# Grouped convolution with attention-weighted per-sample channel mixing and bias

A Trainium2 kernel in raw Bass, and a series of changes to it. Each change is traced through the code, then its result is given.

A prologue turns the conditioning vectors into softmax weights, builds three per-sample matrix tables from them, and derives the bias table `beta`. The main work is 32 steps (`NQ`) of four samples. In each, the tensor engine runs the Toeplitz convolution into four PSUM banks (two in steps 0 to 2), composes the tables into one mixing matrix per sample and applies it through `mix_ps`. The sync engine loads `x_sb`, moves `conv_sb` into `y_sb` and stores `out_sb`; the scalar and vector engines make most of the high and low float32r parts and drain PSUM; the Pool engine copies table entries into the operands of the composition and makes `x_lo` for steps 1 and 2. Most buffers alternate by step parity, and counting semaphores such as `conv_out`, `mix_done`, `out_act` and `stored` order the engines; the last steps of the sync, scalar and vector engines are peeled from their loops.

## The inputs

The reference program's inputs, by name, type and shape:

~~~text
x: float32 [128, 64, 1024]
cond_128: float32 [128, 128]
fside_S_0: float32 [64]
L0_cond_weight: float32 [64, 16, 9]
L0_cond_c_weight: float32 [64, 128]
L1_cond_W0: float32 [128, 128]
L1_cond_b0: float32 [128]
L1_cond_W1: float32 [128, 128]
L1_cond_b1: float32 [128]
L1_cond_W2: float32 [128, 8]
L1_cond_b2: float32 [8]
L1_cond_weight: float32 [8, 64, 64, 1]
L1_cond_bias_k: float32 [8, 64]
L2_cond_W0: float32 [128, 128]
L2_cond_b0: float32 [128]
L2_cond_W1: float32 [128, 128]
L2_cond_b1: float32 [128]
L2_cond_W2: float32 [128, 8]
L2_cond_b2: float32 [8]
L2_cond_weight: float32 [8, 64, 64, 1]
L2_cond_bias_k: float32 [8, 64]
L3_cond_W0: float32 [128, 128]
L3_cond_b0: float32 [128]
L3_cond_W1: float32 [128, 128]
L3_cond_b1: float32 [128]
L3_cond_W2: float32 [128, 8]
L3_cond_b2: float32 [8]
L3_cond_weight: float32 [8, 64, 64, 1]
L3_cond_bias_k: float32 [8, 64]
~~~

## The kernel

This version passes the check below.

~~~python
from contextlib import ExitStack
import numpy as np
import concourse.bass as bass
from concourse import mybir
F32 = mybir.dt.float32
F32R = mybir.dt.float32r
ALU = mybir.AluOpType
ACT = mybir.ActivationFunctionType
AX_X = mybir.AxisListType.X
B, C, L = 128, 64, 1024
G, CG = 4, 16
TAPS, PAD = 9, 4
PH = 8
J = L // PH
QP = PH // 2
JX = J + 1
S = 4
NQ = B // S
PR = S // 2
D = 128
K = 8
KR = K + 1
PARTS = 3
NL = 3
N = S * J
NH = C // 2
NG = 4
TG = NH // NG
NTAB = NL * TG
BIAS_TURNS = (6, 13)
BIAS_PRODUCTS = (2, 9, 15)
CONV_AFTER = {5: (0, 0), 6: (0, 1), 7: (0, 2), 8: (0, 3), 11: (1, 0), 12: (1, 1), 14: (1, 2), 15: (1, 3), 19: (2, 0), 21: (2, 1)}
SPLIT_AT = {2: 1, 11: 2, 18: 3}
POOL_LOW = (1, 2)
ACT_ALONE = (0, 1)
DVE_ALONE = (2, 3)
YHIGH_AT = 17
YLOW_AT = 19
RS = 4
CH = 4
CW = NH * 2 * C // CH
NET = dict(cond=B, w0=NL * D, b01=2 * NL, cw=C, fcol=1, w1=NL * D, w2=NL * K)
FIRST = NET["cond"] + NET["w0"] + NET["b01"]
KEPT = dict(ident=128, parity=2)
ROW = dict(frow=C, b2=NL * K)
TOEP = dict(toep=2 * G * 128, eye_tap=2 * 128)
def columns(tile, widths):
    out, at = {}, 0
    for name, n in widths.items():
        out[name] = tile[:, at:at + n]
        at += n
    return out
def cond_resid_kernel(nc, x_h, net_h, kept_h, row_h, toep_h, mixrow_h, mats_h, out_h):
    with ExitStack() as ctx:
        def sb(name, shape, dt=F32):
            return ctx.enter_context(nc.sbuf_tensor(name, shape, dt))
        def sem(name):
            return ctx.enter_context(nc.semaphore(name))
        bank = [ctx.enter_context(nc.psum_tensor(f"bank{i}", [128, 512], F32)) for i in range(8)]
        conv_ps, mix_ps = bank[0:4], bank[4:6]
        pair_ps, comp_ps = bank[6], bank[7]
        hid1_bank, hid2_bank = (bank[4], bank[6], bank[7]), bank[1:4]
        t_bank = (bank[4], bank[6], bank[7], bank[2], bank[3])
        TB = len(t_bank)
        table = [sb(f"table{n}", [128, B // 2, C]) for n in range(NL)]
        early = columns(table[2][:].rearrange("p b c -> p (b c)"), dict(net=sum(NET.values()), mixrow=NL * K * C))
        net = early["net"]
        mixrow = early["mixrow"][0:C + 1].rearrange("p (n m) -> p n m", n=NL)
        kept = sb("kept", [128, sum(KEPT.values())])
        row = sb("row", [1, sum(ROW.values())])
        part = columns(net, NET)
        cond, cw = part["cond"], part["cw"]
        ident, parity = columns(kept, KEPT).values()
        w0, w1, w2 = (part[n].rearrange("p (n m) -> p n m", n=NL) for n in ("w0", "w1", "w2"))
        b01 = part["b01"].rearrange("p (t n) -> p t n", t=2)
        fcol = part["fcol"][0:C, :]
        frow, b2 = columns(row, ROW).values()
        toep_hi = sb("toep_hi", [128, 2, G, 128], F32R)
        toep_lo = sb("toep_lo", [128, 2, G, 128], F32R)
        ybuf = sb("ybuf", [128, 2, 3, S * QP * J], F32R)
        mrow = ybuf[:, 1, 1:3].rearrange("p t f -> p (t f)")
        ones = sb("ones", [1, B])
        top = sb("top", [B, NL])
        expo = sb("expo", [B, NL, K])
        total = sb("total", [B, NL])
        recip = sb("recip", [B, NL])
        att = sb("att", [B, NL, K])
        mix_f = sb("mix_f", [128, S * G, 2, CG])
        att_pad = mix_f[:].rearrange("b a r o -> b (a r o)")[:, 0:NL * (128 + RS * KR)].bitcast(F32R)
        att_parts = att_pad.rearrange("b (n z) -> b n z", n=NL)[:, :, 0:RS * KR].rearrange(
            "b n (k t) -> b n k t", t=RS)
        att_t = sb("att_t", [128, NL, B], F32R)
        vrow = sb("vrow", [B, C])
        vcol = sb("vcol", [C + 1, B])
        vdup = sb("vdup", [B, G, 2, CG])
        beta = sb("beta", [128, B])
        x_sb = sb("x_sb", [128, 2, G, S, JX])
        x_hi = sb("x_hi", [128, 2, G, S, JX], F32R)
        x_lo = sb("x_lo", [128, 2, G, S, JX], F32R)
        conv_sb = sb("conv_sb", [128, 2, G, N])
        out_sb = sb("out_sb", [128, 2, S, QP * J])
        y_sb, y_hi, y_lo = (ybuf[:, :, t].rearrange("p r (h s j) -> p r h s j", h=QP, s=S) for t in range(3))
        y_sb = y_sb.bitcast(F32)
        mats = x_sb[:, 1].rearrange("p g s j -> p (g s j)")[:, 0:CW]
        mats_hi = conv_sb[:, 1].rearrange("p g n -> p (g n)")[:, 0:CW].bitcast(F32R)
        mats_lo = out_sb[:, 0].rearrange("p s n -> p (s n)")[:, 0:CW].bitcast(F32R)
        vadd = out_sb[:, 0].rearrange("p s n -> p (s n)")[:, CW:CW + C]
        second = columns(out_sb[:, 1].rearrange("p s n -> p (s n)"), dict(TOEP, hid1=NL * B, hid2=NL * B))
        toep, eye_tap = second["toep"], second["eye_tap"]
        toep_all = out_sb[:, 1].rearrange("p s n -> p (s n)")[:, 0:sum(TOEP.values())]
        hid1, hid2 = (second[n].rearrange("p (n b) -> p n b", n=NL) for n in ("hid1", "hid2"))
        a1_pair = sb("a1_pair", [128, 2, PR, C])
        a2_diag = sb("a2_diag", [128, 2, PR, 2 * C])
        a3_diag = sb("a3_diag", [128, 2, PR, 2 * C])
        a21_dup = sb("a21_dup", [128, 2, PR, 2, CG, G])
        mix_hi = sb("mix_hi", [128, 2, S, 128], F32R)
        mix_lo = sb("mix_lo", [128, 2, S, 128], F32R)
        net0_in, net_in, kept_in, toep_in, mats_in, mixrow_in, tab_in = (
            sem(n) for n in ("net0_in", "net_in", "kept_in", "toep_in", "mats_in", "mixrow_in", "tab_in"))
        mrow_zero = sem("mrow_zero")
        mats_hi_set, mats_lo_set, parts_zero, parts_set = (
            sem(n) for n in ("mats_hi_set", "mats_lo_set", "parts_zero", "parts_set"))
        x_in = [sem("x_in0"), sem("x_in1")]
        stored = [sem("stored0"), sem("stored1")]
        ones_set, toep_set, zeros_set = sem("ones_set"), sem("toep_set"), sem("zeros_set")
        hid1_ps, hid1_set, hid2_ps, hid2_set = sem("hid1_ps"), sem("hid1_set"), sem("hid2_ps"), sem("hid2_set")
        c0_ps, c0_set = sem("c0_ps"), sem("c0_set")
        logit_ps, centred, exp_set, att_set = sem("logit_ps"), sem("centred"), sem("exp_set"), sem("att_set")
        softmax_chain, bias_chain = sem("softmax_chain"), sem("bias_chain")
        att_t_ps, att_t_set = sem("att_t_ps"), sem("att_t_set")
        prod_ps, vrow_set, vcol_ps, vcol_set = sem("prod_ps"), sem("vrow_set"), sem("vcol_ps"), sem("vcol_set")
        tab_ps, tab_act, tab_dve = sem("tab_ps"), sem("tab_act"), sem("tab_dve")
        toep_hi_set, toep_lo_set = sem("toep_hi_set"), sem("toep_lo_set")
        xhi_set, xlo_set, conv_done, conv_out = (sem(n) for n in ("xhi_set", "xlo_set", "conv_done", "conv_out"))
        moved = [sem("moved0"), sem("moved1")]
        yhi_set, ylo_set, a3_in = sem("yhi_set"), sem("ylo_set"), sem("a3_in")
        pair_in, a21_ps, a21_set, comp_done = sem("pair_in"), sem("a21_ps"), sem("a21_set"), sem("comp_done")
        mixf_set, mixhi_set, mixlo_set = sem("mixf_set"), sem("mixhi_set"), sem("mixlo_set")
        mix_done, out_act, out_dve = sem("mix_done"), sem("out_act"), sem("out_dve")
        def act_halves(t):
            return () if t in DVE_ALONE else (0, 1) if t in ACT_ALONE else (0,)
        def dve_halves(t):
            return () if t in ACT_ALONE else (0, 1) if t in DVE_ALONE else (1,)
        def act_banks(t):
            return sum(bool(act_halves(u)) for u in range(t))
        def dve_banks(t):
            return sum(bool(dve_halves(u)) for u in range(t))
        PEEL = 4
        def wait(eng, s, value):
            if not isinstance(value, int) or value > 0:
                eng.wait_ge(s, value)
        block = ctx.enter_context(nc.Block())
        @block.sync
        def _(sp):
            def load(q, par):
                sp.dma_start(x_sb[:, par].rearrange("p g s j -> p (g s j)"),
                             x_h[bass.ds(q * 128, 128), :]).then_inc(x_in[par], 16)
            def store(q, par):
                sp.wait_ge(out_dve, q + 1)
                sp.wait_ge(out_act, 3 * q + 3)
                sp.dma_start(out_h[bass.ds(q * 128, 128), :],
                             out_sb[:, par].rearrange("p s n -> p (s n)")).then_inc(stored[par], 16)
            def move(q, par, g):
                if g == 0:
                    wait(sp, ylo_set, q - 1)
                sp.wait_ge(conv_out, 4 * q + g + 1)
                sp.dma_start(y_sb[g::G, par].rearrange("p h s j -> p h (s j)"),
                             conv_sb[:, par, g, :]).then_inc(moved[par], 16)
            sp.dma_start(net[:, 0:FIRST], net_h[:, 0:FIRST]).then_inc(net0_in, 16)
            sp.dma_start(net[:, FIRST:], net_h[:, FIRST:]).then_inc(net_in, 16)
            sp.dma_start(row[:], row_h).then_inc(net_in, 16)
            sp.dma_start(mats, mats_h).then_inc(mats_in, 16)
            sp.dma_start(kept[:], kept_h).then_inc(kept_in, 16)
            sp.dma_start(toep_all, toep_h).then_inc(toep_in, 16)
            load(0, 0)
            sp.wait_ge(mrow_zero, 2)
            for i, (src, ready) in enumerate(((mats_hi, mats_hi_set), (mats_hi, mats_hi_set), (mats_lo, mats_lo_set))):
                sp.wait_ge(ready, 1)
                sp.dma_start(mrow[i::RS].rearrange("k (c n) -> k c n", c=CH).bitcast(F32),
                             src.bitcast(F32)).then_inc(tab_in, 16)
            sp.dma_start(mixrow, mixrow_h).then_inc(mixrow_in, 16)
            load(1, 1)
            sp.wait_ge(xhi_set, 1)
            sp.wait_ge(xlo_set, 1)
            load(2, 0)
            sp.wait_ge(tab_in, 16 * PARTS)
            for g in range(G):
                move(0, 0, g)
            def step(q, par):
                if not isinstance(q, int) or q + 2 < NQ:
                    sp.wait_ge(xhi_set, q + 1)
                    sp.wait_ge(xlo_set, q + 1)
                    load(q + 2, par)
                move(q, par, 0)
                if not isinstance(q, int) or q >= 3:
                    store(q - 3, 1 - par)
                for g in range(1, G):
                    move(q, par, g)
            for q in range(1, PEEL):
                step(q, q % 2)
            with sp.Fori(PEEL // 2, NQ // 2 - 1) as it:
                step(2 * it, 0)
                step(2 * it + 1, 1)
            step(NQ - 2, 0)
            step(NQ - 1, 1)
            for q in range(NQ - 3, NQ - 1):
                store(q, q % 2)
            for h in range(2):
                sp.wait_ge(out_act, 3 * (NQ - 1) + h + 1)
                sp.wait_ge(out_dve, NQ + h)
                rows = slice((NQ - 1) * 128, NQ * 128)
                sp.dma_start(out_h[rows, h * 2 * QP * J:(h + 1) * 2 * QP * J],
                             out_sb[:, 1, 2 * h:2 * h + 2].rearrange("p s n -> p (s n)")).then_inc(stored[1], 16)
            sp.wait_ge(stored[0], 16 * (NQ // 2))
            sp.wait_ge(stored[1], 16 * (NQ // 2 + 1))
        @block.gpsimd
        def _(pool):
            nc.gpsimd.memset(ones[:], 1.0).then_inc(ones_set, 1)
            nc.gpsimd.memset(vcol[:], 1.0).then_inc(ones_set, 1)
            nc.gpsimd.memset(mrow[:, 2 * CW:].bitcast(F32), 0.0).then_inc(mrow_zero, 1)
            nc.gpsimd.memset(att_pad.bitcast(F32), 0.0).then_inc(parts_zero, 1)
            pool.wait_ge(parts_zero, 1)
            nc.gpsimd.memset(att_parts[:, :, K:KR, 0:PARTS:2].bitcast(F32), 1.0).then_inc(parts_zero, 1)
            nc.gpsimd.memset(a2_diag[:], 0.0).then_inc(zeros_set, 1)
            nc.gpsimd.memset(a3_diag[:], 0.0).then_inc(zeros_set, 1)
            pool.wait_ge(zeros_set, 2)
            pool.wait_ge(toep_in, 16)
            taps = toep.rearrange("p (d g m) -> p d g m", d=2, g=G)
            eyes = eye_tap.rearrange("p (d o m) -> p d o m", d=2, o=1)
            nc.gpsimd.tensor_tensor(taps, taps, eyes.to_broadcast([128, 2, G, 128]), ALU.add).then_inc(toep_set, 1)
            def lower_mats(q, par):
                wait(pool, a21_ps, q - 1)
                wait(pool, a3_in, 2 * q if not isinstance(q, int) or q > 1 else 0)
                here = bass.ds(PR * q, PR)
                wait(pool, pair_in, 3 * q)
                nc.gpsimd.tensor_copy(a1_pair[:, par], table[0][:, here, :]).then_inc(pair_in, 1)
                for h in range(2):
                    rows = slice(C * h, C * h + C)
                    pool.wait_ge(pair_in, 3 * q + h + 1)
                    nc.gpsimd.tensor_copy(a2_diag[rows, par, :, C * h:C * h + C],
                                          table[1][rows, here, :]).then_inc(pair_in, 1)
            def upper_mats(q, par):
                wait(pool, comp_done, q - 1)
                pool.wait_ge(pair_in, 3 * q + 3)
                here = bass.ds(PR * q, PR)
                for h in range(2):
                    rows = slice(C * h, C * h + C)
                    wait(pool, a3_in, 2 * q + h)
                    nc.gpsimd.tensor_copy(a3_diag[rows, par, :, C * h:C * h + C],
                                          table[2][rows, here, :]).then_inc(a3_in, 1)
            def tables_full(t):
                pool.wait_ge(tab_act, act_banks(t))
                pool.wait_ge(tab_dve, dve_banks(t))
            for q in POOL_LOW:
                par = q % 2
                pool.wait_ge(xhi_set, q + 1)
                wait(pool, conv_done, 4 * q - 4)
                pool.wait_ge(xlo_set, q)
                nc.gpsimd.tensor_tensor(x_lo[:, par].rearrange("p g s j -> p (g s j)"),
                                        x_sb[:, par].rearrange("p g s j -> p (g s j)"),
                                        x_hi[:, par].rearrange("p g s j -> p (g s j)").bitcast(F32),
                                        ALU.subtract).then_inc(xlo_set, 1)
            tables_full(2 * TG)
            lower_mats(0, 0)
            lower_mats(1, 1)
            pool.wait_ge(pair_in, 6)
            tables_full(NTAB)
            upper_mats(0, 0)
            upper_mats(1, 1)
            def step(q, par):
                lower_mats(q, par)
                upper_mats(q, par)
            for q in range(2, PEEL):
                step(q, q % 2)
            with pool.Fori(PEEL // 2, NQ // 2) as it:
                step(2 * it, 0)
                step(2 * it + 1, 1)
        @block.tensor
        def _(pe):
            mm = nc.tensor.matmul
            def conv(q, par, g, banks=G):
                if g == 0:
                    pe.wait_ge(xhi_set, q + 1)
                    pe.wait_ge(xlo_set, q + 1)
                wait(pe, conv_out, 4 * q + g + 1 - banks)
                o = conv_ps[g % banks][:, :].rearrange("p (s j) -> p s j", s=S)
                for i, (w, v) in enumerate(((toep_hi, x_hi), (toep_lo, x_hi), (toep_hi, x_lo))):
                    for d in range(2):
                        last = mm(o, w[:, d, g, :], v[:, par, g, :, d:d + J], start=i + d == 0, stop=i + d == 3)
                last.then_inc(conv_done, 1)
            def compose_lower(q, par):
                pe.wait_ge(pair_in, 3 * q + 3)
                wait(pe, a21_set, 2 * q)
                for pr in range(PR):
                    last = mm(pair_ps[:, C * pr:C * pr + C], a2_diag[:, par, pr, :], a1_pair[:, par, pr, :],
                              start=True, stop=True)
                last.then_inc(a21_ps, 1)
            def compose_upper(q, par):
                pe.wait_ge(a21_set, 2 * q + 2)
                pe.wait_ge(a3_in, 2 * q + 2)
                wait(pe, mixf_set, 2 * q)
                for pr in range(PR):
                    last = mm(comp_ps[:, 128 * pr:128 * pr + 128],
                              a21_dup[:, par, pr].rearrange("p r i g -> p (r i g)"), a3_diag[:, par, pr, :],
                              start=True, stop=True)
                last.then_inc(comp_done, 1)
            def mix(q, par, s):
                if s == 0:
                    pe.wait_ge(yhi_set, q + 1)
                    pe.wait_ge(ylo_set, q + 1)
                    pe.wait_ge(mixlo_set, q + 1)
                if isinstance(q, int) and q == NQ - 1 and s == S // 2:
                    pe.wait_ge(yhi_set, NQ + 1)
                    pe.wait_ge(ylo_set, NQ + 1)
                if s == 3:
                    pe.wait_ge(out_dve, q + 1)
                else:
                    wait(pe, out_act, 3 * q + s - 1)
                m_hi, m_lo = mix_hi[:, par, s, :], mix_lo[:, par, s, :]
                v_hi, v_lo = y_hi[:, par, :, s, :], y_lo[:, par, :, s, :]
                o = mix_ps[s % 2][:, :].rearrange("p (h j) -> p h j", h=QP)
                mm(o, m_hi, v_hi, start=True, stop=False)
                mm(o, m_lo, v_hi, start=False, stop=False)
                mm(o, m_hi, v_lo, start=False, stop=True).then_inc(mix_done, 1)
            pe.wait_ge(net0_in, 16)
            for n in range(NL):
                mm(hid1_bank[n][:, 0:B], w0[:, n, :], cond, start=True, stop=True).then_inc(hid1_ps, 1)
            pe.wait_ge(net_in, 32)
            for n in range(NL):
                pe.wait_ge(hid1_set, n + 1)
                mm(hid2_bank[n][:, 0:B], w1[:, n, :], hid1[:, n, :], start=True, stop=True).then_inc(hid2_ps, 1)
            pe.wait_ge(ones_set, 2)
            logits = bank[4][:, 0:NL * K]
            mm(logits, ones[:], b2, start=True, stop=False)
            for n in range(NL):
                pe.wait_ge(hid2_set, n + 1)
                mm(logits[:, K * n:K * n + K], hid2[:, n, :], w2[:, n, :], start=False,
                   stop=n == NL - 1).then_inc(logit_ps, 1)
            mm(bank[5][:, 0:C], cond, cw, start=True, stop=False)
            mm(bank[5][:, 0:C], ones[:], frow, start=False, stop=True).then_inc(c0_ps, 1)
            mm(bank[6][0:C, 0:B], cw, cond, start=True, stop=True).then_inc(c0_ps, 1)
            def bias_products(n):
                if n == 0:
                    pe.wait_ge(mixrow_in, 16)
                    pe.wait_ge(c0_set, 2)
                else:
                    pe.wait_ge(vcol_set, n)
                mm(bank[5][:, :], vcol[:], mixrow[:, n, :], start=True, stop=True).then_inc(prod_ps, 1)
            def bias_turn(n):
                pe.wait_ge(vrow_set, n + 1)
                nc.tensor.transpose(bank[5][0:C, 0:B], vrow[:], ident).then_inc(vcol_ps, 1)
            pe.wait_ge(parts_set, 2)
            pe.wait_ge(kept_in, 16)
            for n in range(NL):
                last = nc.tensor.transpose(bank[7][:, B * n:B * n + B], att_pad[:, 128 * n:128 * n + 128].bitcast(F32),
                                           ident)
            last.then_inc(att_t_ps, 1)
            pe.wait_ge(att_t_set, 1)
            pe.wait_ge(tab_in, 16 * PARTS)
            pe.wait_ge(c0_set, 2)
            for t in range(NTAB):
                n, c = divmod(t, TG)
                if t >= TB:
                    pe.wait_ge(tab_act, act_banks(t - TB + 1))
                    pe.wait_ge(tab_dve, dve_banks(t - TB + 1))
                for i in range(NG):
                    at = 2 * C * (NG * c + i)
                    last = mm(t_bank[t % TB][:, B * i:B * i + B], mrow[:, at:at + 2 * C], att_t[:, n, :],
                              start=True, stop=True)
                last.then_inc(tab_ps, 1)
                if t in CONV_AFTER:
                    q, g = CONV_AFTER[t]
                    if (q, g) == (0, 0):
                        pe.wait_ge(toep_hi_set, 1)
                        pe.wait_ge(toep_lo_set, 1)
                    conv(q, q % 2, g, banks=2)
                if t in BIAS_PRODUCTS:
                    bias_products(BIAS_PRODUCTS.index(t))
                if t in BIAS_TURNS:
                    bias_turn(BIAS_TURNS.index(t))
            pe.wait_ge(vrow_set, NL)
            nc.tensor.transpose(bank[5][:, 0:B], vdup[:].rearrange("b g r o -> b (g r o)"),
                                ident).then_inc(vcol_ps, 1)
            conv(2, 0, 2, banks=2)
            pe.wait_ge(tab_act, act_banks(NTAB))
            pe.wait_ge(tab_dve, dve_banks(NTAB))
            compose_lower(0, 0)
            conv(2, 0, 3, banks=2)
            compose_upper(0, 0)
            compose_lower(1, 1)
            pe.wait_ge(conv_out, 12)
            conv(3, 1, 0)
            mix(0, 0, 0)
            pe.wait_ge(vcol_set, NL)
            mix(0, 0, 1)
            compose_upper(1, 1)
            mix(0, 0, 2)
            mix(0, 0, 3)
            conv(3, 1, 1)
            def step(q, par, done=0):
                for g in range(G):
                    if g >= done:
                        conv(q, par, g)
                    if g == 0:
                        compose_lower(q - 1, 1 - par)
                    mix(q - 2, par, g)
                    if g == 1:
                        compose_upper(q - 1, 1 - par)
            step(3, 1, done=2)
            with pe.Fori(PEEL // 2, NQ // 2) as it:
                step(2 * it, 0)
                step(2 * it + 1, 1)
            compose_lower(NQ - 1, 1)
            for s in range(S // 2):
                mix(NQ - 2, 0, s)
            compose_upper(NQ - 1, 1)
            for s in range(S // 2, S):
                mix(NQ - 2, 0, s)
            for s in range(S):
                mix(NQ - 1, 1, s)
        @block.scalar
        def _(act):
            def x_high(q, it, par):
                act.wait_ge(x_in[par], 16 * it + 16)
                wait(act, conv_done, 4 * q - 4)
                nc.scalar.activation(x_hi[:, par].rearrange("p g s j -> p (g s j)"),
                                     x_sb[:, par].rearrange("p g s j -> p (g s j)"), ACT.Copy).then_inc(xhi_set, 1)
            def conv_copy(q, it, par, g, banks=G):
                act.wait_ge(conv_done, 4 * q + g + 1)
                if g == 0:
                    wait(act, moved[par], 16 * G * it)
                nc.scalar.activation(conv_sb[:, par, g, :], conv_ps[g % banks][:, :], ACT.Copy).then_inc(conv_out, 1)
            def y_high(q, it, par):
                act.wait_ge(moved[par], 16 * G * it + 16 * G)
                if par == 1:
                    act.wait_ge(tab_ps, NTAB)
                nc.scalar.activation(y_hi[:, par].rearrange("p h s j -> p (h s j)"),
                                     y_sb[:, par].rearrange("p h s j -> p (h s j)"), ACT.Copy).then_inc(yhi_set, 1)
            def a21_copy(q, par):
                act.wait_ge(a21_ps, q + 1)
                wait(act, comp_done, q - 1)
                for pr in range(PR):
                    src = pair_ps[:, C * pr:C * pr + C].rearrange("p (o g i) -> p o i g", g=G, o=1)
                    nc.scalar.activation(a21_dup[:, par, pr], src.to_broadcast([128, 2, CG, G]),
                                         ACT.Copy).then_inc(a21_set, 1)
            def mix_high(q, par):
                act.wait_ge(mixf_set, 2 * q + 2)
                nc.scalar.activation(mix_hi[:, par].rearrange("p s n -> p (s n)"),
                                     mix_f[:].rearrange("p a r o -> p (a r o)"), ACT.Copy).then_inc(mixhi_set, 1)
            def finish(q, it, par, s):
                act.wait_ge(mix_done, 4 * q + s + 1)
                if s == 0:
                    wait(act, stored[par], 16 * it)
                nc.scalar.activation(out_sb[:, par, s, :], mix_ps[s % 2][:, :], ACT.Identity,
                                     bias=beta[:, bass.ds(S * q + s, 1)]).then_inc(out_act, 1)
            for n in range(NL):
                act.wait_ge(hid1_ps, n + 1)
                if n == 0:
                    act.wait_ge(net0_in, 16)
                nc.scalar.activation(hid1[:, n, :], hid1_bank[n][:, 0:B], ACT.Gelu,
                                     bias=b01[:, 0, n:n + 1]).then_inc(hid1_set, 1)
            for n in range(NL):
                act.wait_ge(hid2_ps, n + 1)
                nc.scalar.activation(hid2[:, n, :], hid2_bank[n][:, 0:B], ACT.Gelu,
                                     bias=b01[:, 1, n:n + 1]).then_inc(hid2_set, 1)
            act.wait_ge(centred, 1)
            nc.scalar.activation(expo[:], expo[:], ACT.Exp).then_inc(exp_set, 1)
            act.wait_ge(toep_set, 1)
            nc.scalar.activation(toep_hi[:].rearrange("p d g m -> p (d g m)"), toep,
                                 ACT.Copy).then_inc(toep_hi_set, 1)
            x_high(0, 0, 0)
            def table_bank(t):
                n, c = divmod(t, TG)
                act.wait_ge(tab_ps, t + 1)
                for half in act_halves(t):
                    src = t_bank[t % TB][C * half:C * half + C, :].rearrange("m (i p h) -> m p i h", i=NG, h=2)
                    at = NH * half + NG * c
                    for h in range(2):
                        last = nc.scalar.activation(table[n][C * h:C * h + C, :, at:at + NG],
                                                    src[:, :, :, h], ACT.Copy)
                    if half == act_halves(t)[-1]:
                        last.then_inc(tab_act, 1)
            for t in range(NTAB):
                table_bank(t)
                if t - 1 in CONV_AFTER:
                    q, g = CONV_AFTER[t - 1]
                    conv_copy(q, q // 2, q % 2, g, banks=2)
                if t == YHIGH_AT:
                    y_high(0, 0, 0)
                if t in SPLIT_AT:
                    q = SPLIT_AT[t]
                    x_high(q, q // 2, q % 2)
                if t - 1 in BIAS_TURNS:
                    act.wait_ge(vcol_ps, BIAS_TURNS.index(t - 1) + 1)
                    nc.scalar.activation(vcol[0:C, :], bank[5][0:C, 0:B], ACT.Copy).then_inc(vcol_set, 1)
            conv_copy(2, 1, 0, 2, banks=2)
            a21_copy(0, 0)
            y_high(1, 0, 1)
            conv_copy(2, 1, 0, 3, banks=2)
            act.wait_ge(vcol_ps, NL)
            nc.scalar.activation(beta[:], bank[5][:, 0:B], ACT.Copy).then_inc(vcol_set, 1)
            a21_copy(1, 1)
            mix_high(0, 0)
            conv_copy(3, 1, 1, 0)
            act.wait_ge(vcol_set, NL)
            finish(0, 0, 0, 0)
            x_high(4, 2, 0)
            mix_high(1, 1)
            finish(0, 0, 0, 2)
            def step(q, it, par, it_next, done=0):
                if not done and (not isinstance(q, int) or q + 1 < NQ):
                    x_high(q + 1, it_next, 1 - par)
                finish(q - 3, 0, 1 - par, 3)
                if not done:
                    conv_copy(q, it, par, 0)
                a21_copy(q - 1, 1 - par)
                finish(q - 2, it - 1, par, 0)
                conv_copy(q, it, par, 1)
                conv_copy(q, it, par, 2)
                mix_high(q - 1, 1 - par)
                finish(q - 2, it - 1, par, 2)
                conv_copy(q, it, par, 3)
            step(3, 1, 1, 2, done=1)
            with act.Fori(PEEL // 2, NQ // 2 - 1) as it:
                step(2 * it, it, 0, it)
                step(2 * it + 1, it, 1, it + 1)
            step(NQ - 2, NQ // 2 - 1, 0, NQ // 2 - 1)
            step(NQ - 1, NQ // 2 - 1, 1, NQ // 2)
            finish(NQ - 3, 0, 1, 3)
            a21_copy(NQ - 1, 1)
            finish(NQ - 2, NQ // 2 - 1, 0, 0)
            mix_high(NQ - 1, 1)
            act.wait_ge(moved[1], 16 * G * (NQ // 2))
            act.wait_ge(mix_done, 4 * (NQ - 2))
            for h in range(2):
                nc.scalar.activation(y_hi[:, 1, :, 2 * h:2 * h + 2, :], y_sb[:, 1, :, 2 * h:2 * h + 2, :],
                                     ACT.Copy).then_inc(yhi_set, 1)
            finish(NQ - 2, NQ // 2 - 1, 0, 2)
            finish(NQ - 2, NQ // 2 - 1, 0, 3)
            finish(NQ - 1, NQ // 2 - 1, 1, 0)
            finish(NQ - 1, NQ // 2 - 1, 1, 2)
        @block.vector
        def _(dve):
            def x_low(q, par):
                dve.wait_ge(xhi_set, q + 1)
                wait(dve, conv_done, 4 * q - 4)
                nc.vector.tensor_tensor(x_lo[:, par].rearrange("p g s j -> p (g s j)"),
                                        x_sb[:, par].rearrange("p g s j -> p (g s j)"),
                                        x_hi[:, par].rearrange("p g s j -> p (g s j)").bitcast(F32),
                                        ALU.subtract).then_inc(xlo_set, 1)
            def y_high(q, it, par):
                dve.wait_ge(moved[par], 16 * G * it + 16 * G)
                wait(dve, mix_done, 4 * q - 4)
                v, hi = (t[:, par].rearrange("p h s j -> p (h s j)") for t in (y_sb, y_hi))
                nc.vector.tensor_copy(hi, v).then_inc(yhi_set, 1)
            def y_low(q, par):
                dve.wait_ge(yhi_set, q + 1)
                v, hi, lo = (t[:, par].rearrange("p h s j -> p (h s j)") for t in (y_sb, y_hi, y_lo))
                nc.vector.tensor_tensor(lo, v, hi.bitcast(F32), ALU.subtract).then_inc(ylo_set, 1)
            def mix_full(q):
                dve.wait_ge(comp_done, q + 1)
                src = comp_ps[:, 0:S * C].rearrange("p (a o) -> p a o", o=CG)
                for r in range(2):
                    nc.vector.tensor_scalar(mix_f[:, :, r, :], src, parity[:, r:r + 1], None,
                                            ALU.mult).then_inc(mixf_set, 1)
            def mix_low(q, par):
                dve.wait_ge(mixhi_set, q + 1)
                nc.vector.tensor_tensor(mix_lo[:, par].rearrange("p s n -> p (s n)"),
                                        mix_f[:].rearrange("p a r o -> p (a r o)"),
                                        mix_hi[:, par].rearrange("p s n -> p (s n)").bitcast(F32),
                                        ALU.subtract).then_inc(mixlo_set, 1)
            def finish(q, it, par, s):
                dve.wait_ge(mix_done, 4 * q + s + 1)
                if s == 1:
                    wait(dve, stored[par], 16 * it)
                nc.vector.tensor_scalar(out_sb[:, par, s, :], mix_ps[s % 2][:, :],
                                        beta[:, bass.ds(S * q + s, 1)], None, ALU.add).then_inc(out_dve, 1)
            def bias_sum(n):
                dve.wait_ge(prod_ps, n + 1)
                if n == 0:
                    dve.wait_ge(c0_set, 2)
                terms = mix_f[:].rearrange("b g r i -> b (g r i)").rearrange("b (k c) -> b k c", k=K)
                nc.vector.tensor_tensor(terms, bank[5][:, :].rearrange("b (k c) -> b k c", k=K),
                                        att[:, n, :].unsqueeze(2).to_broadcast([B, K, C]),
                                        ALU.mult).then_inc(bias_chain, 1)
                dve.wait_ge(bias_chain, 3 * n + 1)
                nc.vector.tensor_reduce(vadd, terms.rearrange("b k c -> b c k"), AX_X,
                                        ALU.add).then_inc(bias_chain, 1)
                dve.wait_ge(bias_chain, 3 * n + 2)
                nc.vector.tensor_tensor(vrow[:], vrow[:], vadd, ALU.add).then_inc(bias_chain, 1)
                dve.wait_ge(bias_chain, 3 * n + 3)
                if n < NL - 1:
                    nc.vector.tensor_copy(top[:, 0:1], vrow[:, 0:1]).then_inc(vrow_set, 1)
                else:
                    src = vrow[:].rearrange("b (g o i) -> b g o i", g=G, o=1)
                    nc.vector.tensor_copy(vdup[:], src.to_broadcast([B, G, 2, CG])).then_inc(vrow_set, 1)
            nc.vector.memset(mrow[:, 0:2 * CW].bitcast(F32), 0.0).then_inc(mrow_zero, 1)
            dve.wait_ge(mats_in, 16)
            nc.vector.tensor_copy(mats_hi, mats).then_inc(mats_hi_set, 1)
            dve.wait_ge(mats_hi_set, 1)
            nc.vector.tensor_tensor(mats_lo, mats, mats_hi.bitcast(F32), ALU.subtract).then_inc(mats_lo_set, 1)
            logits = bank[4][:, 0:NL * K].rearrange("b (n k) -> b n k", n=NL)
            dve.wait_ge(logit_ps, NL)
            nc.vector.tensor_reduce(top[:], logits, AX_X, ALU.max).then_inc(softmax_chain, 1)
            dve.wait_ge(softmax_chain, 1)
            nc.vector.tensor_tensor(expo[:], logits, top[:].unsqueeze(2).to_broadcast([B, NL, K]),
                                    ALU.subtract).then_inc(centred, 1)
            dve.wait_ge(exp_set, 1)
            nc.vector.tensor_reduce(total[:], expo[:], AX_X, ALU.add).then_inc(softmax_chain, 1)
            dve.wait_ge(softmax_chain, 2)
            nc.vector.reciprocal(recip[:], total[:]).then_inc(softmax_chain, 1)
            dve.wait_ge(softmax_chain, 3)
            nc.vector.tensor_tensor(att[:], expo[:], recip[:].unsqueeze(2).to_broadcast([B, NL, K]),
                                    ALU.mult).then_inc(att_set, 1)
            dve.wait_ge(parts_zero, 2)
            dve.wait_ge(att_set, 1)
            twice = att[:].unsqueeze(3).to_broadcast([B, NL, K, 2])
            high = att_parts[:, :, 0:K, 0:PARTS:2]
            nc.vector.tensor_copy(high, twice).then_inc(parts_set, 1)
            dve.wait_ge(parts_set, 1)
            nc.vector.tensor_tensor(att_parts[:, :, 0:K, 1], att[:], high[:, :, :, 0].bitcast(F32),
                                    ALU.subtract).then_inc(parts_set, 1)
            dve.wait_ge(c0_ps, 2)
            nc.vector.tensor_copy(vrow[:], bank[5][:, 0:C]).then_inc(c0_set, 1)
            dve.wait_ge(ones_set, 2)
            nc.vector.tensor_scalar(vcol[0:C, :], bank[6][0:C, 0:B], fcol, None, ALU.add).then_inc(c0_set, 1)
            dve.wait_ge(att_t_ps, 1)
            nc.vector.tensor_copy(att_t[:], bank[7][:, 0:NL * B].rearrange("k (n b) -> k n b", n=NL)).then_inc(att_t_set, 1)
            dve.wait_ge(toep_hi_set, 1)
            nc.vector.tensor_tensor(toep_lo[:].rearrange("p d g m -> p (d g m)"), toep,
                                    toep_hi[:].rearrange("p d g m -> p (d g m)").bitcast(F32),
                                    ALU.subtract).then_inc(toep_lo_set, 1)
            x_low(0, 0)
            def table_bank(t):
                n, c = divmod(t, TG)
                dve.wait_ge(tab_ps, t + 1)
                for half in dve_halves(t):
                    src = t_bank[t % TB][C * half:C * half + C, :].rearrange("m (i p h) -> m p i h", i=NG, h=2)
                    at = NH * half + NG * c
                    for h in range(2):
                        last = nc.vector.tensor_copy(table[n][C * h:C * h + C, :, at:at + NG], src[:, :, :, h])
                    if half == dve_halves(t)[-1]:
                        last.then_inc(tab_dve, 1)
            for t in range(NTAB):
                table_bank(t)
                q = SPLIT_AT.get(t - 1)
                if q is not None and q not in POOL_LOW:
                    dve.wait_ge(xlo_set, q)
                    x_low(q, q % 2)
                if t - 1 in BIAS_PRODUCTS:
                    bias_sum(BIAS_PRODUCTS.index(t - 1))
                if t == YLOW_AT:
                    y_low(0, 0)
            mix_full(0)
            mix_low(0, 0)
            y_low(1, 1)
            dve.wait_ge(vcol_set, NL)
            finish(0, 0, 0, 1)
            mix_full(1)
            mix_low(1, 1)
            dve.wait_ge(xlo_set, 4)
            def step(q, it, par, it_prev):
                if not isinstance(q, int) or q + 1 < NQ:
                    x_low(q + 1, 1 - par)
                y_high(q - 1, it_prev, 1 - par)
                finish(q - 2, it - 1, par, 1)
                mix_full(q - 1)
                y_low(q - 1, 1 - par)
                mix_low(q - 1, 1 - par)
            step(3, 1, 1, 1)
            with dve.Fori(PEEL // 2, NQ // 2 - 1) as it:
                step(2 * it, it, 0, it - 1)
                step(2 * it + 1, it, 1, it)
            step(NQ - 2, NQ // 2 - 1, 0, NQ // 2 - 2)
            step(NQ - 1, NQ // 2 - 1, 1, NQ // 2 - 1)
            mix_full(NQ - 1)
            mix_low(NQ - 1, 1)
            finish(NQ - 2, NQ // 2 - 1, 0, 1)
            for h in range(2):
                dve.wait_ge(yhi_set, NQ + h)
                half = (slice(None), 1, slice(None), slice(2 * h, 2 * h + 2))
                nc.vector.tensor_tensor(y_lo[half], y_sb[half], y_hi[half].bitcast(F32),
                                        ALU.subtract).then_inc(ylo_set, 1)
            finish(NQ - 1, NQ // 2 - 1, 1, 1)
            finish(NQ - 1, NQ // 2 - 1, 1, 3)
def toeplitz(weight):
    w = weight.reshape(G, CG, CG, TAPS)
    out = np.zeros((CG, PH, 2, G, 2, CG, QP), weight.dtype)
    for p in range(PH):
        for n in range(PH):
            for d in range(2):
                tap = p + PH * d - n
                if 0 <= tap < TAPS:
                    out[:, p, d, :, n % 2, :, n // 2] = w[:, :, :, tap].transpose(2, 0, 1)
    return out.reshape(128, 2, G, 128)
def kernel(**inputs):
    import concourse.bacc as bacc
    from concourse.bass_utils import run_bass_kernel_spmd
    a = {k: np.asarray(v) for k, v in inputs.items()}
    f = np.float32
    mixes = [f"L{n}_cond_" for n in (1, 2, 3)]
    x = np.pad(a["x"], ((0, 0), (0, 0), (PAD, PH - PAD)))
    x = x.reshape(NQ, S, G, CG, JX, PH).transpose(0, 3, 5, 2, 1, 4).reshape(NQ * 128, G * S * JX)
    eye_tap = np.zeros((CG, PH, 2, 2, CG, QP), f)
    for c in range(CG):
        for n in range(PH):
            d, p = divmod(n + PAD, PH)
            eye_tap[c, p, d, n % 2, c, n // 2] = 1
    parity = np.zeros((2, CG, G, 2), f)
    parity[0, :, :, 0] = 1
    parity[1, :, :, 1] = 1
    eye = np.eye(C, dtype=f)
    def table_rows(w, m_is_out):
        w = np.concatenate([w, eye[None]])
        w = w if m_is_out else w.transpose(0, 2, 1)
        return w.reshape(KR, C, 2, NH).transpose(0, 3, 2, 1)
    def pack(parts, widths):
        parts = [np.asarray(parts[n]).reshape(-1, w) for n, w in widths.items()]
        rows = max(len(p) for p in parts)
        return np.concatenate([np.pad(p, ((0, rows - len(p)), (0, 0))) for p in parts], 1)
    ws = [a[p + "weight"].reshape(K, C, C) for p in mixes]
    net = {
        "cond": a["cond_128"].T,
        "w0": np.stack([a[p + "W0"] for p in mixes], 1),
        "w1": np.stack([a[p + "W1"] for p in mixes], 1),
        "w2": np.stack([a[p + "W2"] for p in mixes], 1),
        "b01": np.stack([np.stack([a[p + b] for p in mixes], 1) for b in ("b0", "b1")], 1),
        "cw": a["L0_cond_c_weight"].T,
        "fcol": a["fside_S_0"],
    }
    biask = np.stack([a[p + "bias_k"].reshape(K * C) for p in mixes])
    arrays = {
        "x": x,
        "net": pack(net, NET),
        "kept": pack({"ident": np.eye(128, dtype=f), "parity": parity.reshape(128, 2)}, KEPT),
        "row": pack({"frow": a["fside_S_0"], "b2": np.concatenate([a[p + "b2"] for p in mixes])}, ROW),
        "toep": pack({"toep": toeplitz(a["L0_cond_weight"]), "eye_tap": eye_tap}, TOEP),
        "mixrow": np.concatenate([np.stack([w.transpose(2, 0, 1).reshape(C, K * C) for w in ws], 1),
                                  biask[None]]),
        "mats": np.pad(np.stack([table_rows(w, n == 0) for n, w in enumerate(ws)]).reshape(NL * KR, CH * CW),
                       ((0, 128 // RS - NL * KR), (0, 0))).reshape(128, CW),
    }
    nc = bacc.Bacc("TRN2", target_bir_lowering=False, num_devices=1)
    sent, args = {}, []
    for name, v in arrays.items():
        v = np.ascontiguousarray(v)
        sent[f"in_{name}"] = v
        args.append(nc.dram_tensor(f"in_{name}", v.shape, mybir.dt.from_np(v.dtype), kind="ExternalInput").ap())
    args.append(nc.dram_tensor("out", (NQ * 128, S * QP * J), F32, kind="ExternalOutput").ap())
    cond_resid_kernel(nc, *args)
    got = run_bass_kernel_spmd(nc, [sent], core_ids=[0]).results[0]["out"]
    return got.reshape(NQ, G, 2, CG, S, QP, J).transpose(0, 4, 1, 3, 6, 5, 2).reshape(B, C, L)
~~~

## The check

Each version is built for the chip and then run in the instruction-level simulator with its race detector on. The run must end, and the outputs must be finite and agree with the reference within bounds. A version can fail by a data race (a PSUM bank conflict among them), a semaphore race, a deadlock, NaN or inf, wrong values, a read of memory that it has not written, or a refusal by the build. The simulator fills memory that was never written with NaN and refuses most reads of bytes that still belong to an earlier tile.

## Change 1, to the kernel above

~~~diff
--- before.py
+++ after.py
@@ -312,7 +312,13 @@
                 if isinstance(q, int) and q == NQ - 1 and s == S // 2:
                     pe.wait_ge(yhi_set, NQ + 1)
                     pe.wait_ge(ylo_set, NQ + 1)
-                if s == 3:
+                if isinstance(q, int) and q == NQ - 2:
+                    pe.wait_ge(conv_out, 4 * (NQ - 1) + s + 1)
+                elif isinstance(q, int) and q == NQ - 1 and s < 2:
+                    pe.wait_ge(out_act, 3 * (NQ - 3) + s + 2)
+                elif isinstance(q, int) and q == NQ - 1:
+                    pe.wait_ge(*((a21_set, 2 * NQ) if s == 2 else (mixf_set, 2 * NQ)))
+                elif s == 3:
                     pe.wait_ge(out_dve, q + 1)
                 else:
                     wait(pe, out_act, 3 * q + s - 1)
~~~

The change gives mix new waits for steps NQ - 2 and NQ - 1, on conv_out, out_act, a21_set or mixf_set. Two things are to be checked: whether each wait for step NQ - 2 implies that finish has read the previous contents of mix_ps[s % 2], and whether each wait for step NQ - 1 implies the same of the bank it overwrites.

With `NQ` = 32, `mix(NQ - 2, 0, 0)` waits for `conv_out` at 4 * 31 + 0 + 1 = 125 and writes `mix_ps[0]`, which is `bank[4]`. That bank holds the output of mix(29, 1, 2). Its reader is the scalar engine's finish of step 29, slice 2, which raises `out_act` to 3 * 29 + 2 = 89. The `else` branch would have asked for 3 * 30 - 1 = 89.

The 125th `conv_out` comes from `conv_copy` of step 31, group 0. In the scalar `step(NQ - 1, ...)`, `mix_high(30, 0)` and then this finish come later. Waiting for `mixlo_set` at 31 does cover `mix_high(30, 0)`, because `mix_low` waited for `mixhi_set`. No wait covers the finish behind it. The matmul can write bank 4 during that read, a collision the Trainium skill's PSUM page says hardware does not arbitrate.

Step 31 is at fault too: slice 0 waits for `out_act` 89, while `bank[4]` then holds mix(30, 0, 2), whose reader makes it 92. The tensor engine meets step 30 first.

Verdict: it fails with a data race.

Result: the version failed with a data race.

~~~text
PsumBankConflict: PSUM bank conflict (core 0): PE WRITE(bank4) and the earlier Activation READ(bank4) both use PSUM bank 4, partitions 0-31, and nothing orders them: the earlier instruction is Activation instruction #402 and engine PE is only synchronized with Activation instructions through #401. Two engines may not access one 2048-byte PSUM bank within the same 32-partition quadrant at the same time, reads included and whether or not their bytes overlap (here partitions 0-127 on Activation and 0-127 on PE): the bank is one single-ported RAM per partition and the hardware does not arbitrate. On trn2 the NEFF runs to completion and NRT reports TRAINIUM_NC_ERROR_TYPE_PSUM_COLLISION (NRT_EXEC_COMPLETED_WITH_ERR, code 1004), a colliding read can return corrupted data and a colliding Activation or DVE write is mostly dropped; measured for every pairing of a PE write, an Activation read or write and a DVE read or write in one block, clean across quadrants and across banks. Order the two with a semaphore wait, or put them on different banks. (neuron-cc's scheduler fences such pairs, in a pass concourse does not run; Tile serializes the accesses to each PSUM bank.)
[cut]
~~~

## Change 2, to the kernel above

~~~diff
--- before.py
+++ after.py
@@ -203,16 +203,22 @@
                 step(2 * it + 1, 1)
             step(NQ - 2, 0)
             step(NQ - 1, 1)
-            for q in range(NQ - 3, NQ - 1):
-                store(q, q % 2)
-            for h in range(2):
-                sp.wait_ge(out_act, 3 * (NQ - 1) + h + 1)
-                sp.wait_ge(out_dve, NQ + h)
-                rows = slice((NQ - 1) * 128, NQ * 128)
-                sp.dma_start(out_h[rows, h * 2 * QP * J:(h + 1) * 2 * QP * J],
-                             out_sb[:, 1, 2 * h:2 * h + 2].rearrange("p s n -> p (s n)")).then_inc(stored[1], 16)
-            sp.wait_ge(stored[0], 16 * (NQ // 2))
-            sp.wait_ge(stored[1], 16 * (NQ // 2 + 1))
+            store(NQ - 3, 1)
+            def store_part(q, par, s):
+                if s % 2 == 0:
+                    sp.wait_ge(out_act, 3 * q + s // 2 + 1)
+                elif s == 3 and q < NQ - 1:
+                    sp.wait_ge(out_act, 3 * q + 3)
+                else:
+                    sp.wait_ge(out_dve, q + 1 + s // 2)
+                rows = slice(q * 128, q * 128 + 128)
+                sp.dma_start(out_h[rows, s * QP * J:(s + 1) * QP * J], out_sb[:, par, s]).then_inc(stored[par], 16)
+            for s in (0, 2, 3, 1):
+                store_part(NQ - 2, 0, s)
+            for s in range(S):
+                store_part(NQ - 1, 1, s)
+            sp.wait_ge(stored[0], 16 * (NQ // 2 - 1 + S))
+            sp.wait_ge(stored[1], 16 * (NQ // 2 - 1 + S))
         @block.gpsimd
         def _(pool):
             nc.gpsimd.memset(ones[:], 1.0).then_inc(ones_set, 1)
~~~

The change stores steps NQ - 2 and NQ - 1 one slice at a time through store_part and raises the closing waits on stored. Two things are to be checked: whether each out_act or out_dve threshold in store_part is reached only after finish has written that slice of out_sb, and whether the closing stored values equal the increments of all stores of each parity.

On the scalar engine `finish` handles slices 0, 2 and 3 of every step up to 30, in that order, so `out_act` passes 3q + 1, 3q + 2 and 3q + 3. For step 30 `store_part` asks for 91, 92 and 93. Slice 1 belongs to the vector engine, whose finish makes `out_dve` 31, the value asked for. In step 31 the scalar engine finishes slices 0 and 2, giving 94 and 95; the vector engine finishes 1 and 3, giving 32 and 33. `store_part` asks for exactly these, so each transfer follows the write of its 512 columns.

Parity 0 has 15 whole stores, steps 0 to 28, and four parts: 16 * 19 = 304. Parity 1 has 15, steps 1 to 29, and four parts: 304. Both closing waits are 16 * (15 + 4) = 304.

`finish` of steps 30 and 31 waits for `stored[par]` at 240, the 15 whole stores. The first part of each parity needs a slice finished after that wait, so no part can fill the count early or block it.

Verdict: it passes the check.

Result: the version passed the check.

## Change 3, on top of change 2

~~~diff
--- before.py
+++ after.py
@@ -59,6 +59,12 @@
         bank = [ctx.enter_context(nc.psum_tensor(f"bank{i}", [128, 512], F32)) for i in range(8)]
         conv_ps, mix_ps = bank[0:4], bank[4:6]
         pair_ps, comp_ps = bank[6], bank[7]
+        def mix_bank(q, s):
+            if isinstance(q, int) and q == NQ - 2:
+                return conv_ps[s]
+            if isinstance(q, int) and q == NQ - 1:
+                return (mix_ps[0], mix_ps[1], pair_ps, comp_ps)[s]
+            return mix_ps[s % 2]
         hid1_bank, hid2_bank = (bank[4], bank[6], bank[7]), bank[1:4]
         t_bank = (bank[4], bank[6], bank[7], bank[2], bank[3])
         TB = len(t_bank)
@@ -318,13 +324,19 @@
                 if isinstance(q, int) and q == NQ - 1 and s == S // 2:
                     pe.wait_ge(yhi_set, NQ + 1)
                     pe.wait_ge(ylo_set, NQ + 1)
-                if s == 3:
+                if isinstance(q, int) and q == NQ - 2:
+                    pe.wait_ge(conv_out, 4 * (NQ - 1) + s + 1)
+                elif isinstance(q, int) and q == NQ - 1 and s < 2:
+                    pe.wait_ge(out_act, 3 * (NQ - 3) + s + 2)
+                elif isinstance(q, int) and q == NQ - 1:
+                    pe.wait_ge(*((a21_set, 2 * NQ) if s == 2 else (mixf_set, 2 * NQ)))
+                elif s == 3:
                     pe.wait_ge(out_dve, q + 1)
                 else:
                     wait(pe, out_act, 3 * q + s - 1)
                 m_hi, m_lo = mix_hi[:, par, s, :], mix_lo[:, par, s, :]
                 v_hi, v_lo = y_hi[:, par, :, s, :], y_lo[:, par, :, s, :]
-                o = mix_ps[s % 2][:, :].rearrange("p (h j) -> p h j", h=QP)
+                o = mix_bank(q, s)[:, :].rearrange("p (h j) -> p h j", h=QP)
                 mm(o, m_hi, v_hi, start=True, stop=False)
                 mm(o, m_lo, v_hi, start=False, stop=False)
                 mm(o, m_hi, v_lo, start=False, stop=True).then_inc(mix_done, 1)
@@ -413,14 +425,22 @@
                     if g == 1:
                         compose_upper(q - 1, 1 - par)
             step(3, 1, done=2)
-            with pe.Fori(PEEL // 2, NQ // 2) as it:
+            with pe.Fori(PEEL // 2, NQ // 2 - 1) as it:
                 step(2 * it, 0)
                 step(2 * it + 1, 1)
+            step(NQ - 2, 0)
+            conv(NQ - 1, 1, 0)
+            compose_lower(NQ - 2, 0)
+            conv(NQ - 1, 1, 1)
+            compose_upper(NQ - 2, 0)
+            conv(NQ - 1, 1, 2)
             compose_lower(NQ - 1, 1)
-            for s in range(S // 2):
-                mix(NQ - 2, 0, s)
+            conv(NQ - 1, 1, 3)
+            mix(NQ - 3, 1, 0)
             compose_upper(NQ - 1, 1)
-            for s in range(S // 2, S):
+            for s in range(1, S):
+                mix(NQ - 3, 1, s)
+            for s in range(S):
                 mix(NQ - 2, 0, s)
             for s in range(S):
                 mix(NQ - 1, 1, s)
@@ -457,7 +477,7 @@
                 act.wait_ge(mix_done, 4 * q + s + 1)
                 if s == 0:
                     wait(act, stored[par], 16 * it)
-                nc.scalar.activation(out_sb[:, par, s, :], mix_ps[s % 2][:, :], ACT.Identity,
+                nc.scalar.activation(out_sb[:, par, s, :], mix_bank(q, s)[:, :], ACT.Identity,
                                      bias=beta[:, bass.ds(S * q + s, 1)]).then_inc(out_act, 1)
             for n in range(NL):
                 act.wait_ge(hid1_ps, n + 1)
@@ -531,16 +551,26 @@
                 step(2 * it, it, 0, it)
                 step(2 * it + 1, it, 1, it + 1)
             step(NQ - 2, NQ // 2 - 1, 0, NQ // 2 - 1)
-            step(NQ - 1, NQ // 2 - 1, 1, NQ // 2)
-            finish(NQ - 3, 0, 1, 3)
+            finish(NQ - 4, 0, 0, 3)
+            conv_copy(NQ - 1, NQ // 2 - 1, 1, 0)
+            a21_copy(NQ - 2, 0)
+            conv_copy(NQ - 1, NQ // 2 - 1, 1, 1)
+            mix_high(NQ - 2, 0)
+            conv_copy(NQ - 1, NQ // 2 - 1, 1, 2)
             a21_copy(NQ - 1, 1)
-            finish(NQ - 2, NQ // 2 - 1, 0, 0)
+            conv_copy(NQ - 1, NQ // 2 - 1, 1, 3)
+            finish(NQ - 3, NQ // 2 - 2, 1, 0)
             mix_high(NQ - 1, 1)
+            finish(NQ - 3, NQ // 2 - 2, 1, 2)
+            finish(NQ - 3, NQ // 2 - 2, 1, 3)
             act.wait_ge(moved[1], 16 * G * (NQ // 2))
             act.wait_ge(mix_done, 4 * (NQ - 2))
-            for h in range(2):
+            def y_high_half(h):
                 nc.scalar.activation(y_hi[:, 1, :, 2 * h:2 * h + 2, :], y_sb[:, 1, :, 2 * h:2 * h + 2, :],
                                      ACT.Copy).then_inc(yhi_set, 1)
+            y_high_half(0)
+            y_high_half(1)
+            finish(NQ - 2, NQ // 2 - 1, 0, 0)
             finish(NQ - 2, NQ // 2 - 1, 0, 2)
             finish(NQ - 2, NQ // 2 - 1, 0, 3)
             finish(NQ - 1, NQ // 2 - 1, 1, 0)
@@ -579,7 +609,7 @@
                 dve.wait_ge(mix_done, 4 * q + s + 1)
                 if s == 1:
                     wait(dve, stored[par], 16 * it)
-                nc.vector.tensor_scalar(out_sb[:, par, s, :], mix_ps[s % 2][:, :],
+                nc.vector.tensor_scalar(out_sb[:, par, s, :], mix_bank(q, s)[:, :],
                                         beta[:, bass.ds(S * q + s, 1)], None, ALU.add).then_inc(out_dve, 1)
             def bias_sum(n):
                 dve.wait_ge(prod_ps, n + 1)
@@ -678,15 +708,23 @@
                 step(2 * it, it, 0, it - 1)
                 step(2 * it + 1, it, 1, it)
             step(NQ - 2, NQ // 2 - 1, 0, NQ // 2 - 2)
-            step(NQ - 1, NQ // 2 - 1, 1, NQ // 2 - 1)
+            y_high(NQ - 2, NQ // 2 - 1, 0)
+            dve.wait_ge(mixlo_set, NQ - 2)
+            mix_full(NQ - 2)
+            y_low(NQ - 2, 0)
+            mix_low(NQ - 2, 0)
+            dve.wait_ge(mixlo_set, NQ - 1)
             mix_full(NQ - 1)
-            mix_low(NQ - 1, 1)
-            finish(NQ - 2, NQ // 2 - 1, 0, 1)
-            for h in range(2):
+            finish(NQ - 3, NQ // 2 - 2, 1, 1)
+            def y_low_half(h):
                 dve.wait_ge(yhi_set, NQ + h)
                 half = (slice(None), 1, slice(None), slice(2 * h, 2 * h + 2))
                 nc.vector.tensor_tensor(y_lo[half], y_sb[half], y_hi[half].bitcast(F32),
                                         ALU.subtract).then_inc(ylo_set, 1)
+            mix_low(NQ - 1, 1)
+            y_low_half(0)
+            y_low_half(1)
+            finish(NQ - 2, NQ // 2 - 1, 0, 1)
             finish(NQ - 1, NQ // 2 - 1, 1, 1)
             finish(NQ - 1, NQ // 2 - 1, 1, 3)
 def toeplitz(weight):
~~~

The change reorders the closing steps on the tensor, scalar and vector engines and sends the last two steps' mixes to banks chosen by mix_bank. Two things are to be checked: whether every bank from mix_bank has been read by its earlier consumers before mix writes it, and whether every mix(NQ - 3, 1, s) has read mix_hi and mix_lo before mix_high(NQ - 1, 1) and mix_low(NQ - 1, 1) overwrite them.

`mix(NQ - 2, 0, s)` writes `conv_ps[s]`, last read by `conv_copy` of step 31, group s; that copy raises `conv_out` to 125 + s, the value awaited. For step 31, slices 0 and 1 reuse banks 4 and 5 after finish of step 29, slices 2 and 3, which make `out_act` 89 and 90, the values awaited. Slices 2 and 3 take `pair_ps` and `comp_ps`, whose last readers make `a21_set` and `mixf_set` 64. Every bank is free.

`mix_high(NQ - 1, 1)` rewrites all of `mix_hi[:, 1]`. Ahead of it the scalar engine has waited for `mix_done` 117, mix(29, 1, 0), and for `mixf_set` 64, which follows `compose_upper(NQ - 1, 1)`. On the tensor engine mix(29, 1, 1) comes after that composition, so its reads of `mix_hi[:, 1, 1, :]` are unordered with the write. `act.wait_ge(mix_done, 4 * (NQ - 2))` stands only behind it.

`mix_low(NQ - 1, 1)` has the same fault: the vector engine has seen `mix_done` 118, so slices 2 and 3 may still read `mix_lo`. It waits for `mixhi_set`, hence `mix_high` is met first.

Verdict: it fails with a data race.

Result: the version failed with a data race.

~~~text
RaceCondition: Single-core race (core 0)
WRITE(mix_hi) without proper synchronization with prior op READ(mix_hi) which is PE instruction #1368, but this WRITE is only synchronized with PE instructions through #1365.
Prior Instruction I-1095 :  PE Matmult out=[dt.float32@bank5_set:[[512, 128], [1, 512]]] in=[dt.float32r@ybuf_set+10368:[[12288, 128], [512, 4], [1, 128]], dt.float32r@mix_hi_set+640:[[1024, 128], [1, 128]]] start_tensor_calc=False stop_tensor_calc=True tile_size=(128, 128) tile_position=(0, 0)  update:S[mix_done]++1
Current Instruction I-1537 : ACT Activation wait:S[mixf_set]>=64 out=[dt.float32r@mix_hi_set+512:[[1024, 128], [1, 512]]] in=[dt.float32@mix_f_set:[[512, 128], [1, 512]], 0, 1, 0] func=ActivationFunctionType.Copy  update:S[mixhi_set]++1
~~~
